# A change to a kernel

A Trainium2 kernel in raw Bass. Each change is traced through the code before it is run; then its result is given, and at the end why.

## The inputs

From the reference program:

~~~python
kernel_name = 'mk_xattn_ffn_d1_seqx_r4_3c2c3c'
~~~

The reference program's inputs, by name, type and shape:

~~~text
x: float32 [16, 256, 256]
ctx_1024: float32 [16, 256, 256]
L0_xattn_ifgate_w: float32 [16, 768]
L0_xattn_ifgate_b: float32 [16]
L0_xattn_outnorm_w: float32 [256]
L0_ffn_w1_w: float32 [1024, 256]
L0_ffn_w1_s: float32 [1024]
L0_ffn_w2_w: float32 [1024, 256]
L0_ffn_w2_s: float32 [1024]
L0_ffn_h1_w: float32 [1024, 1024]
L0_ffn_h1_s: float32 [1024]
L0_ffn_h2_w: float32 [1024, 1024]
L0_ffn_h2_s: float32 [1024]
L0_ffn_w3_w: float32 [256, 1024]
L0_ffn_w3_s: float32 [256]
~~~

## The kernel

This version passes the check below. Parts that the changes do not touch are left out, as marked.

~~~python
from contextlib import ExitStack
import numpy as np
import concourse.bass as bass
from concourse import mybir
ALU = mybir.AluOpType
ACT = mybir.ActivationFunctionType
AX = mybir.AxisListType
F32 = mybir.dt.float32
F32R = mybir.dt.float32r
BF16 = mybir.dt.bfloat16
I32 = mybir.dt.int32
P = 128
BATCH, SEQ, DIM = 16, 256, 256
HEADS, DH = 8, 32
HID = 1024
TILES = SEQ // P
CH = DIM // P
KH = HID // P
ROWGRP = P // DH
DV = DH + 1
# ... lines 21 to 27 left out
W = 2
PAIRS = BATCH // W
NT = W * SEQ
Q = W * TILES
BH = W * HEADS
UNIT = 1024
# ... lines 34 to 37 left out
UNIT_W3 = UNIT_H2 + KH
UNITS = UNIT_W3 + KH * DIM // UNIT
COLS = UNITS * UNIT
# ... lines 41 to 45 left out
ROW_G, ROW_FLOOR, ROW_CHUNK = 0, 32, 64
ROWS = ROW_CHUNK + BH
GATE_COLS = ROW_FLOOR + BH
COMPARED_BEFORE_LAST = 6
RSQRT_STEPS = 11
NORM_STEPS = 3 + RSQRT_STEPS
# ... lines 52 to 54 left out
RESIDUAL_STEPS = 3
# ... lines 56 to 58 left out
def build(nc, x, x_t, ctx_tok, ctx_t, gate_w, gate_b, outnorm_w, w_cols, scales, w3_s, out):
    with ExitStack() as stack:
        def sb(name, shape, dt=F32):
# ... lines 62 to 71 stand in the diff
        z2_hi, z2_lo = h_hi[1][:, 0:CH], h_lo[1][:, 0:CH]
        decay = sb("decay", [P, BH * SEQ])
# ... lines 74 to 76 left out
        xs = [sb(f"xs{n}", [P, Q, DIM]) for n in range(2)]
        z = sb("z", [P, Q, DIM])
        zT_buf = sb("zT", [P, CH, NT])
# ... lines 80 to 83 left out
        num = sb("num", [P, Q * HEADS * DV])
        cols = sb("cols", [P, TILES, ROWS])
        e_cols = sb("e_cols", [P, TILES, 2, BH])
        floor = sb("floor", [P, W, TILES, HEADS])
        k_wt = num[:, 0:W * HEADS * DH].rearrange("p (b h d) -> p b h d", b=W, d=DH)
# ... lines 89 to 99 stand in the diff
        head_mask = sb("head_mask", [P, CH, ROWGRP, DV])
        gw = sb("gw", [P, 2 * CH, STRIP])
        gates_in = sb("gates_in", [GATE_COLS, SEQ])
        scl = sb("scl", [P, 4, KH])
        gb_in = sb("gb_in", [GATE_COLS, 1])
        gb = sb("gb", [GATE_COLS, 1])
# ... lines 106 to 112 stand in the diff
        inexact = sb("inexact", [P, UNITS])
        inexact_sum = sb("inexact_sum", [P, 1])
        general = sb("general", [1, 1], I32)
        ones = sb("ones", [P, 1])
        ps_f = stack.enter_context(nc.psum_tensor("ps_f", [P, 4, NT], F32))
        ps_a = stack.enter_context(nc.psum_tensor("ps_a", [P, 4, NT], F32))
        s_alone = sem("s_alone")
# ... lines 120 to 123 left out
        s_w3s = sem("s_w3s")
# ... lines 125 to 162 left out
        s_inexact_all = sem("s_inexact_all")
# ... lines 164 to 177 stand in the diff
        s_zT = sem("s_zT")
        s_zTe = sem("s_zTe")
# ... lines 180 to 202 left out
        s_near = sem("s_near")
# ... lines 204 to 210 stand in the diff
        s_z2hi = sem("s_z2hi")
        s_z2lo = sem("s_z2lo")
# ... lines 213 to 219 left out
        s_gelu = sem("s_gelu")
# ... lines 221 to 232 stand in the diff
            return work[:, 0:CH] if first(j) else zT_buf[:]
        def ctxT(j):
            return work[:, CH:2 * CH] if first(j) else ctxT_buf[:]
        def moment_spread(k):
            per_token = z[:].rearrange("p q d -> p (q d)").rearrange("p (k t q) -> p k q t", k=2, q=Q)[:, k]
            return per_token.rearrange("p (o q) t -> p o q t", o=1).to_broadcast([P, CH, Q, P])
        def by_tile(a):
            return a.rearrange("p c (q t) -> p c q t", q=Q)
# ... lines 241 to 247 left out
        rows_out = ps_a[:, 2, SEQ:SEQ + TILES * ROWS]
# ... lines 249 to 263 left out
        def value_out(j, b, t):
            if first(j):
                return (ps_f if b else ps_a)[:, 2 + t, 0:HEADS * DV]
# ... lines 267 to 272 stand in the diff
            if not (isinstance(value, int) and value <= 0):
                eng.wait_ge(semaphore, value)
        def score_tiles(b):
            return decay[:, b * HEADS * SEQ:(b + 1) * HEADS * SEQ].rearrange("p (c r n) -> p c r n", c=CH, r=ROWGRP)
        def decay_of(b, h, t):
            at = ((b * HEADS + h) * TILES + t) * P
# ... lines 279 to 289 left out
        def if_general(eng, path, flag=None):
            with eng.If((load_general(eng) if flag is None else flag) != 0):
                with eng.Fori(0, PAIRS) as i:
                    path(i)
        block = stack.enter_context(nc.Block())
# ... lines 295 to 316 stand in the diff
            def load_ctxT(j):
                reuse(sp, s_qk, W * j if j > 1 else 0)
# ... lines 319 to 323 left out
            def load_x(j):
                reuse(sp, s_out, 16 * (j - 1))
                sp.dma_start(xs[j % 2][:], x[j]).then_inc(s_xin[j % 2], 16)
            def sort_gates(j):
# ... lines 328 to 336 left out
                for k, r0 in enumerate((ROW_G, ROW_FLOOR)):
                    for b in range(W):
                        at = slice(r0 + b * HEADS, r0 + (b + 1) * HEADS)
# ... lines 340 to 346 left out
            def spread_max(j):
# ... lines 348 to 353 left out
                for b in range(W):
                    part = slice(b * HEADS, (b + 1) * HEADS)
                    sp.dma_start(decay[:, b * HEADS * SEQ:(b + 1) * HEADS * SEQ].rearrange("p (h t) -> p h t", h=HEADS),
# ... lines 357 to 375 stand in the diff
                else:
                    sp.wait_ge(s_inexact, n - RAW + 1)
                sp.dma_start(raw(n), w_cols[:, n * UNIT:(n + 1) * UNIT]).then_inc(s_raw[n % RAW], 16)
            sp.dma_start(xs[0][:, 0:TILES], x[0][:, 0:TILES]).then_inc(s_x_first[0], 16)
# ... lines 380 to 385 left out
            sp.dma_start(gain_b[:], outnorm_w.to_broadcast([P, DIM])).then_inc(s_gain, 16)
            sp.dma_start(scl[:], scales).then_inc(s_scl, 16)
# ... lines 388 to 395 stand in the diff
                if j < PAIRS and j > 1:
                    load_x(j)
# ... lines 398 to 415 stand in the diff
                    store_last(i)
# ... lines 417 to 434 stand in the diff
                        sp.wait_ge(s_mm, 2 * KH * g + q - 2 * STAGE + 1)
                    sp.sem_inc(s_alone, 1)
                    sp.dma_start(stage[:, q % STAGE * UNIT:(q % STAGE + 1) * UNIT], w_cols[:, u * UNIT:(u + 1) * UNIT])\
# ... lines 438 to 444 stand in the diff
        @block.gpsimd
        def _(pool):
            pool.memset(gb_in[:], 0.0).then_inc(s_gb0, 1)
            def load_weights(loads):
                for n in loads:
                    layer, units = LOADS[n]
                    start = sum(u for _, u in LOADS[:n]) * UNIT
                    part = slice(start, start + units * UNIT)
                    pool.dma_start(wgt[:, part], w_cols[:, part]).then_inc(s_wgt[layer], 16)
            def place_gate_weights():
# ... lines 455 to 457 left out
                src = gw_in.rearrange("p c (k g) -> p c k g", k=2)
                pool.tensor_copy(dst[:, 0:CH], src[:, 0:CH]).then_inc(s_gw_plain, 1)
                pool.tensor_tensor(dst[:, CH:2 * CH], src[:, CH:2 * CH], src[:, 2 * CH:3 * CH], ALU.add).then_inc(s_gw_plain, 1)
            def place_sorted_gate_weights():
# ... lines 462 to 465 left out
                pool.tensor_tensor(gw[:, CH:2 * CH, 0:2 * HEADS], gw_in[:, CH:2 * CH], gw_in[:, 2 * CH:3 * CH], ALU.add).then_inc(s_gw_whole, 1)
# ... lines 467 to 473 stand in the diff
                last.then_inc(s_kwt, 1)
            def first_gain():
# ... lines 476 to 478 left out
                for q, ready in enumerate((s_near_first, s_num_first, s_near, s_num)):
                    if q == TILES:
                        pool.wait_ge(s_floored, 1)
                    pool.wait_ge(ready, 1)
                    src = heads.rearrange("p (q h) e -> p q h e", q=Q)[:, q, :, 0:DH]
# ... lines 484 to 518 left out
        def _(act):
# ... lines 520 to 597 left out
            def keep_keys_part():
                act.wait_ge(s_keys_part, 1)
                act.activation(keys_part, gate_of(1)[0:GATE_COLS], ACT.Copy).then_inc(s_keys_kept, 1)
            def centre_first():
                act.wait_ge(s_mean, 1)
                for q in CENTRED:
                    act.activation(z2[:, q], x1_first(q), ACT.Identity, bias=minus_mean[:, q:q + 1]).then_inc(s_centred, 1)
            def scale_first():
                act.wait_ge(s_norm_root, 1)
# ... lines 607 to 621 stand in the diff
                act.activation(work[:, m % 2], ps_f[:, bank], ACT.Silu, scale=scl[:, 0, m:m + 1]).then_inc(s_silu, 1)
            def hi_1(i, m):
                act.wait_ge(s_hf, KH * i + m + 1)
                act.activation(h_hi[0][:, m], work[:, 2 + m % 2], ACT.Copy).then_inc(s_hi1, 1)
            def gelu(i, layer, m):
# ... lines 627 to 632 left out
                act.activation(work[:, m % GELU], ps_f[:, (turn_of(i) + m) % 4], ACT.Gelu,
                               scale=scl[:, 2 + layer, m:m + 1]).then_inc(s_gelu, 1)
                act.wait_ge(s_gelu, n + 1)
                act.activation(h_hi[1 - layer][:, m], work[:, m % GELU], ACT.Copy).then_inc(s_hi, 1)
            def batch(i, a_stage, g_stage):
                j, g = i + 1, i + 2
                for m in range(KH):
# ... lines 640 to 647 stand in the diff
                    for b in range(W):
# ... lines 649 to 653 left out
                for m in range(KH):
                    gelu(i, 1, m)
                    if g_stage and m == 2:
                        take_gate_strips(g)
# ... lines 658 to 667 stand in the diff
            root(0, nw[:, 1, 0:Q], nw[:, 0, 0:Q], nw[:, 3, 0:Q])
# ... lines 669 to 690 left out
            softplus(1)
# ... lines 692 to 704 stand in the diff
        def _(dve):
            count = {}
            def link(chain, base, ins):
                count[chain] = count.get(chain, 0) + 1
                ins.then_inc(chain, 1)
                dve.wait_ge(chain, base + count[chain])
# ... lines 711 to 755 left out
            def norm_rsqrt(chain, j):
                rsqrt(chain, NORM_STEPS * j - NORM_STEPS, nw, Q)
                assert count[chain] == NORM_STEPS
            def norm_apply(j, src, dst, done):
                for q in range(Q):
                    last = dve.tensor_scalar(dst[:, q], src[:, q], mv[:, q, 0:1], nw[:, 3, q:q + 1], ALU.subtract, ALU.mult)
                last.then_inc(done, 1)
                dve.wait_ge(done, j)
            def norm_1_stats(j):
# ... lines 765 to 768 left out
                norm_stats(s_norm1, j, xs[j] if plain(j) else z)
            def norm_1_apply(j):
# ... lines 771 to 790 stand in the diff
                f = f_row
                dve.tensor_tensor_scan(f, f, f, 0.0, ALU.add, ALU.max).then_inc(s_scan, 1)
            def shift_g(j):
# ... lines 794 to 797 left out
                dve.scalar_tensor_tensor(g, g, CAP, f, ALU.mult, ALU.add).then_inc(s_scan, 1)
# ... lines 799 to 952 left out
            def residual(j):
# ... lines 954 to 956 left out
                dve.tensor_tensor(h, h, per_head, ALU.mult).then_inc(s_resid, 1)
                dve.wait_ge(s_resid, n + 1)
                split = h.rearrange("p (q h) d -> p q h d", q=Q)
                gain = gain_b[:].rearrange("p (o h d) -> p o h d", o=1, d=DH).to_broadcast([P, Q, HEADS, DH])
                dve.tensor_tensor(split, split, gain, ALU.mult).then_inc(s_resid, 1)
                dve.wait_ge(s_resid, n + 2)
                dve.wait_ge(*x_landed(j))
# ... lines 964 to 970 stand in the diff
                    dve.wait_ge(s_z2hi, 1)
# ... lines 972 to 978 stand in the diff
                dve.wait_ge(s_silu, n + 1)
# ... lines 980 to 982 left out
                dve.scalar_tensor_tensor(work[:, 2 + m % 2], ps_f[:, bank], scl[:, 1, m:m + 1], work[:, m % 2],
                                         ALU.mult, ALU.mult).then_inc(s_hf, 1)
            def lo_1(i, m):
                dve.wait_ge(s_hi1, KH * i + m + 1)
                dve.tensor_tensor(h_lo[0][:, m], work[:, 2 + m % 2], h_hi[0][:, m].bitcast(F32), ALU.subtract).then_inc(s_lo1, 1)
            def lo(i, layer, m):
                dve.wait_ge(s_hi, 2 * KH * i + KH * layer + m + 1)
# ... lines 990 to 1029 stand in the diff
                        weights_in(dve, layer)
                dve.wait_ge(s_raw[n % RAW], 16 * (n // RAW) + 16)
                if n >= 2:
                    dve.wait_ge(s_inexact, n - 1)
                dve.scalar_tensor_tensor(marks(n), raw(n), 1.0, wgt[:, n * UNIT:(n + 1) * UNIT].bitcast(F32),
                                         ALU.mult, ALU.not_equal, accum_out=inexact[:, n:n + 1]).then_inc(s_inexact, 1)
            def sum_inexact():
                dve.wait_ge(s_inexact, UNITS)
                dve.tensor_reduce(inexact_sum[:], inexact[:], AX.X, ALU.add).then_inc(s_inexact_sum, 1)
            def batch(i, a_stage, g_stage, last=False):
# ... lines 1040 to 1051 left out
                for m in range(KH):
                    lo(i, 0, m)
                    if a_stage and m == 1:
                        weigh_scores(j, 1)
                    if g_stage and m == 3:
# ... lines 1057 to 1063 stand in the diff
                        take_far(j)
                    if g_stage and m == 6:
# ... lines 1066 to 1071 left out
                if a_stage:
                    mix_square(j)
# ... lines 1074 to 1084 stand in the diff
                    if g_stage and m == 2:
                        scan_m(g)
                    if last:
                        compare(COMPARED_BEFORE_LAST + KH + m)
                    elif a_stage and not g_stage and m >= KH - COMPARED_BEFORE_LAST:
                        compare(m - KH + COMPARED_BEFORE_LAST)
# ... lines 1091 to 1097 stand in the diff
                    finish(i)
            dve.memset(rows[:], 0.0).then_inc(s_cleared, 1)
            dve.memset(state[:, 0:2 * SEQ], 0.0).then_inc(s_cleared, 1)
# ... lines 1101 to 1103 left out
            dve.tensor_scalar(gb[:], gb_in[:], 1.0 / CAP, None, ALU.mult).then_inc(s_gb, 1)
# ... lines 1105 to 1125 left out
            scan_f(1)
# ... lines 1127 to 1144 stand in the diff
        def _(pe):
            def turn(src, to, done):
                for c in range(CH):
                    for q in range(Q):
                        last = pe.transpose(to[:, c, q * P:(q + 1) * P], src[:, q, c * P:(c + 1) * P], ident[:])
                last.then_inc(done, 1)
# ... lines 1151 to 1157 left out
            def turn_first(src, ready, half_done, done):
                for q in range(Q):
                    pe.wait_ge(ready, q + 1)
                    for c in range(CH):
# ... lines 1162 to 1170 stand in the diff
                    if first(j) and base == 0:
                        pe.wait_ge(s_zTe if c else s_zTe_first, 1)
                    for b in range(W):
                        at = slice(HEADS * (1 - b), HEADS * (1 - b) + GATE_COLS)
# ... lines 1175 to 1177 left out
            def plain_gates_keys(j):
                pe.wait_ge(s_gw_plain, 3)
                pe.wait_ge(s_ctxT[j], 16)
                if j:
                    to = gate_of(1)[0:GATE_COLS]
                    for c in range(CH):
                        for b in range(W):
                            at = slice(HEADS * (1 - b), HEADS * (1 - b) + GATE_COLS)
# ... lines 1186 to 1244 left out
            def scores(j, b):
                if b == 0:
# ... lines 1247 to 1252 stand in the diff
                else:
                    pe.wait_ge(s_smat, SMAT_STEPS * j + ROWGRP)
                for t in range(TILES):
                    for c in range(CH):
                        for r in range(ROWGRP):
                            d = slice(r * DH, (r + 1) * DH)
                            col = (c * TILES + t) * P
                            at = slice((b * TILES + t) * P, (b * TILES + t + 1) * P)
# ... lines 1261 to 1296 left out
            def read_state(j):
                pe.wait_ge(s_state, j + 1)
                for b in range(W):
                    at = slice((b * TILES + 1) * P, (b * TILES + 2) * P)
# ... lines 1301 to 1305 left out
            def columns(u, col, width, as_is):
                if as_is:
                    slot = ORDER.index(u) % STAGE
                    return stage[:, slot * UNIT + col:slot * UNIT + col + width]
                return wgt[:, u * UNIT + col:u * UNIT + col + width]
            def moving(a, as_is):
                return a.bitcast(F32) if as_is else a
# ... lines 1313 to 1319 stand in the diff
                for half, base in enumerate((UNIT_W1, UNIT_W2)):
                    if as_is and m % per == 0:
                        pe.wait_ge(*unit_landed(i - PAIRS, base + m // per))
# ... lines 1323 to 1371 left out
            def count_inexact():
                pe.wait_ge(s_inexact_sum, 1)
# ... lines 1374 to 1407 stand in the diff
                    pe.wait_ge(s_y, W * i)
                weights_in(pe, 0)
                if not first(i):
                    pe.wait_ge(s_z2lo, i + 1)
                if first(i):
                    first_swiglu()
                for m in range(1 if first(i) else 0, KH):
# ... lines 1415 to 1420 stand in the diff
                    if a_stage and m == 3:
# ... lines 1422 to 1424 left out
                        values(j, 0, 0)
                        values(j, 0, 1)
# ... lines 1427 to 1434 stand in the diff
                    if a_stage and m == 7:
                        read_state(j)
# ... lines 1437 to 1493 left out
            pe.wait_ge(s_zTe, 2)
            first_turn_z2()
            keep_clock(2, ps_a[:, 2])
# ... lines 1497 to 1503 stand in the diff
           L0_ffn_w2_s, L0_ffn_h1_w, L0_ffn_h1_s, L0_ffn_h2_w, L0_ffn_h2_s, L0_ffn_w3_w, L0_ffn_w3_s):
# ... lines 1505 to 1522 left out
    w_cols = np.ascontiguousarray(w_units.transpose(1, 0, 2).reshape(P, COLS))
    scales = np.ascontiguousarray(np.stack([np.asarray(s).reshape(KH, P) for s in
# ... lines 1525 to 1527 left out
    for k, r0 in enumerate((ROW_G, ROW_FLOOR)):
        for b in range(W):
            gate_b[r0 + b * HEADS:r0 + (b + 1) * HEADS, 0] = np.asarray(L0_xattn_ifgate_b)[k * HEADS:(k + 1) * HEADS]
# ... lines 1531 to 1541 stand in the diff
~~~

## The check

Each version is built for the chip and then run in the instruction-level simulator with its race detector on. The run must end, and the outputs must be finite and agree with the reference within bounds. A version can fail by a data race, a semaphore race, a deadlock, NaN or inf, wrong values, a read of memory that it has not written, or a refusal by the build. The simulator fills memory that was never written with NaN and refuses most reads of bytes that still belong to an earlier tile.

## Change 1, to the kernel above

~~~diff
--- before.py
+++ after.py
@@ -62,10 +62,11 @@
             return stack.enter_context(nc.sbuf_tensor(name, shape, dt))
         def sem(name):
             return stack.enter_context(nc.semaphore(name))
-        x1_kept = nc.dram_tensor("x1_kept", [PAIRS, P, Q, DIM], F32, kind="Internal").ap()
+        x1_kept = nc.dram_tensor("x1_kept", [PAIRS, P, CH, NT], F32, kind="Internal").ap()
+        z2_kept = nc.dram_tensor("z2_kept", [PAIRS, P, CH, NT], F32, kind="Internal").ap()
         m_rows = nc.dram_tensor("m_rows", [BH, SEQ], F32, kind="Internal").ap()
         gate_rows = nc.dram_tensor("gate_rows", [P, P], F32, kind="Internal").ap()
-        moment_rows = nc.dram_tensor("moment_rows", [2, P, Q], F32, kind="Internal").ap()
+        moment_rows = [nc.dram_tensor(f"moment_rows{n}", [2, P, Q], F32, kind="Internal").ap() for n in range(2)]
         wgt = sb("wgt", [P, COLS], F32R)
         h_hi = [sb(f"h_hi{n}", [P, KH, NT], F32R) for n in range(2)]
         h_lo = [sb(f"h_lo{n}", [P, KH, NT], F32R) for n in range(2)]
@@ -89,11 +90,12 @@
         heads = num[:].rearrange("p (n e) -> p n e", e=DV)
         gw_in = num[:, 512:512 + 3 * CH * 2 * HEADS].rearrange("p (c g) -> p c g", g=2 * HEADS)
         z2 = num[:, 0:Q * DIM].rearrange("p (q d) -> p q d", q=Q)
-        y_tmp = num[:, 0:Q * DIM].rearrange("p (b n) -> p b n", b=W)
-        w3s_b = sb("w3s_b", [P, DIM])
+        z2_turned = num[:, 0:Q * DIM].rearrange("p (c n) -> p c n", c=CH)
+        w3s = sb("w3s", [P, CH])
+        gw_wide = sb("gw_wide", [P, 2 * CH * 2 * ROW_FLOOR])
         ident_half = num[:, 672:672 + P // 2].bitcast(BF16)
         future_half = num[:, 736:736 + P // 2].bitcast(BF16)
-        gw_plain = w3s_b[:].rearrange("p (c g) -> p c g", g=2 * ROW_FLOOR)
+        gw_plain = gw_wide[:].rearrange("p (c g) -> p c g", g=2 * ROW_FLOOR)
         gain_b = sb("gain_b", [P, DIM])
         ident = sb("ident", [P, P])
         future = sb("future", [P, P])
@@ -106,7 +108,7 @@
         stats = sb("stats", [P, Q, 6])
         mv = sb("mv", [P, Q, 2])
         minus_mean = sb("minus_mean", [P, Q])
-        moments = sb("moments", [P, 2, Q])
+        moments = [sb(f"moments{n}", [P, 2, Q]) for n in range(2)]
         nw = sb("nw", [P, 4, Q])
         rms = sb("rms", [P, 4, Q * HEADS])
         den = sb("den", [P, 2, Q * HEADS])
@@ -164,14 +166,16 @@
         s_general = sem("s_general")
         s_unit = [sem(f"s_unit{n}") for n in range(STAGE)]
         s_x1in = sem("s_x1in")
+        s_z2in = sem("s_z2in")
+        s_z2_taken = sem("s_z2_taken")
         s_zin = sem("s_zin")
         s_xin = [sem(f"s_xin{n}") for n in range(2)]
         s_ctxT = [sem(f"s_ctxT{n}") for n in range(2)]
         s_v = sem("s_v")
         s_norm1 = sem("s_norm1")
-        s_moments = sem("s_moments")
-        s_moments_out = sem("s_moments_out")
-        s_moments_in = sem("s_moments_in")
+        s_moments = [sem(f"s_moments{n}") for n in range(2)]
+        s_moments_out = [sem(f"s_moments_out{n}") for n in range(2)]
+        s_moments_in = [sem(f"s_moments_in{n}") for n in range(2)]
         s_xT = sem("s_xT")
         s_xT_centred = sem("s_xT_centred")
         s_z = sem("s_z")
@@ -204,7 +208,11 @@
         s_num = sem("s_num")
         s_mix = sem("s_mix")
         s_resid = sem("s_resid")
+        s_x1turn = sem("s_x1turn")
+        s_x1T = sem("s_x1T")
         s_x1kept = sem("s_x1kept")
+        s_z2kept = sem("s_z2kept")
+        s_z2_centred = sem("s_z2_centred")
         s_norm2 = sem("s_norm2")
         s_z2 = sem("s_z2")
         s_z2T = sem("s_z2T")
@@ -221,12 +229,11 @@
         s_hi = sem("s_hi")
         s_lo = sem("s_lo")
         s_ymm = sem("s_ymm")
-        s_ysc = sem("s_ysc")
         s_y = sem("s_y")
         s_out = sem("s_out")
-        s_tail_scaled = sem("s_tail_scaled")
+        s_tail_ymm = sem("s_tail_ymm")
         s_tail_y = sem("s_tail_y")
-        s_tail_out = [sem(f"s_tail_out{n}") for n in range(Q - 1)]
+        s_tail_out = [sem(f"s_tail_out{n}") for n in range(CH)]
         def first(j):
             return isinstance(j, int) and j == 0
         def zT(j):
@@ -267,6 +274,8 @@
             return ps_a[:, 2 + b, 0:HEADS * DV]
         def resident(i):
             return xs[i % 2] if isinstance(i, int) else xs[0]
+        def resident_turned(i):
+            return resident(i)[:].rearrange("p q d -> p (q d)").rearrange("p (c n) -> p c n", c=CH)
         def turn_of(i):
             return 2 * i % 4 if isinstance(i, int) else 0
         def reuse(eng, semaphore, value):
@@ -295,22 +304,26 @@
         def raw(n):
             return decay[:, n % RAW * UNIT:(n % RAW + 1) * UNIT]
         def marks(n):
-            return z[:].rearrange("p q d -> p (q d)")[:, n % 2 * UNIT // 2:(n % 2 + 1) * UNIT // 2].bitcast(BF16)
+            return zT_buf[:].rearrange("p c n -> p (c n)")[:, n % 2 * UNIT // 2:(n % 2 + 1) * UNIT // 2].bitcast(BF16)
         @block.sync
         def _(sp):
             def load_z(j):
                 if j > W:
                     sp.wait_ge(s_zTe, j)
+                    sp.wait_ge(s_z2, j - W)
                 else:
                     sp.wait_ge(s_zT, j)
                 sp.dma_start(z[:], x[j]).then_inc(s_zin, 16)
-            def spread_moments(j):
-                sp.wait_ge(s_moments, j - W + 1)
-                reuse(sp, s_moments_in, 16 * (j - W))
-                sp.dma_start(moment_rows.rearrange("k p q -> p k q"), moments[:]).then_inc(s_moments_out, 16)
-                sp.wait_ge(s_moments_out, 16 * (j - W) + 16)
+            def spread_moments(n, turn):
+                rows_out = moment_rows[n]
+                sp.wait_ge(s_moments[n], turn + 1)
+                reuse(sp, s_moments_in[n], 16 * turn)
+                sp.dma_start(rows_out.rearrange("k p q -> p k q"), moments[n][:]).then_inc(s_moments_out[n], 16)
+                sp.wait_ge(s_moments_out[n], 16 * turn + 16)
+                if n:
+                    sp.wait_ge(s_zTe, min(turn + 3, PAIRS))
                 sp.dma_start(z[:].rearrange("p q d -> p (q d)"),
-                             moment_rows.rearrange("(o k) p q -> o (k p q)", o=1).to_broadcast([P, 2 * NT])).then_inc(s_moments_in, 16)
+                             rows_out.rearrange("(o k) p q -> o (k p q)", o=1).to_broadcast([P, 2 * NT])).then_inc(s_moments_in[n], 16)
             def load_xT(j):
                 sp.wait_ge(s_farmm, j)
                 sp.dma_start(zT(j), x_t[j]).then_inc(s_xT, 16)
@@ -357,19 +370,26 @@
                                  m_rows[part].rearrange("(o h) t -> o h t", o=1).to_broadcast([P, HEADS, SEQ]))\
                       .then_inc(s_mall[b], 16)
             def keep_x1(j):
-                sp.wait_ge(s_resid, RESIDUAL_STEPS * (j + 1))
-                sp.dma_start(x1_kept[j], xs[j % 2][:]).then_inc(s_x1kept, 16)
+                sp.wait_ge(s_x1T, j + 1)
+                sp.dma_start(x1_kept[j], resident_turned(j)).then_inc(s_x1kept, 16)
+            def keep_z2(j):
+                if first(j):
+                    sp.wait_ge(s_z2_taken, 1)
+                else:
+                    sp.wait_ge(s_z2, j)
+                sp.dma_start(z2_kept[j], z2_turned).then_inc(s_z2kept, 16)
             def store(i):
                 sp.wait_ge(s_y, W * (i + 1))
-                sp.dma_start(out[i], xs[i % 2][:]).then_inc(s_out, 16)
+                sp.dma_start(out[i], resident_turned(i)).then_inc(s_out, 16)
             def store_last(i):
-                for q in range(Q):
-                    b, t = q // TILES, q % TILES
-                    if t:
-                        sp.wait_ge(s_y, W * i + b + 1)
-                    else:
-                        sp.wait_ge(s_tail_y, b + 1)
-                    sp.dma_start(out[i][:, q], xs[i % 2][:, q]).then_inc(s_out if q == Q - 1 else s_tail_out[q], 16)
+                left = slice(0, SEQ)
+                sp.wait_ge(s_y, W * i + 1)
+                sp.dma_start(out[i][:, 0], resident_turned(i)[:, 0]).then_inc(s_tail_out[0], 16)
+                sp.wait_ge(s_tail_y, 1)
+                sp.dma_start(out[i][:, 1, left], resident_turned(i)[:, 1, left]).then_inc(s_tail_out[1], 16)
+                right = slice(SEQ, NT)
+                sp.wait_ge(s_y, W * i + 2)
+                sp.dma_start(out[i][:, 1, right], resident_turned(i)[:, 1, right]).then_inc(s_out, 16)
             def load_raw(n):
                 if n < RAW:
                     sp.wait_ge(s_mix, MIX_STEPS * (PAIRS - 1))
@@ -388,8 +408,9 @@
             keep_rows(1)
             spread_max(1)
             sp.wait_ge(s_gate, 2)
-            sp.dma_start(w3s_b[:], w3_s.to_broadcast([P, DIM])).then_inc(s_w3s, 16)
+            sp.dma_start(w3s[:], w3_s).then_inc(s_w3s, 16)
             load_v(1)
+            keep_z2(0)
             keep_x1(0)
             for i in range(PAIRS):
                 j, g = i + 1, i + 2
@@ -398,18 +419,22 @@
                 if g < PAIRS:
                     load_z(g)
                     load_ctxT(g)
-                    spread_moments(g)
+                    spread_moments(0, g - W)
                     load_xT(g)
                     load_v(g)
                     sort_gates(g)
                 if j < PAIRS:
+                    spread_moments(1, j - 1)
                     keep_x1(j)
                 if g < PAIRS:
                     keep_rows(g)
                     spread_max(g)
+                if j < PAIRS - 1:
+                    keep_z2(j)
                 if i == PAIRS - 2:
                     for n in range(COMPARED_BEFORE_LAST + RAW):
                         load_raw(n)
+                    keep_z2(j)
                 if i == PAIRS - 1:
                     for n in range(COMPARED_BEFORE_LAST + RAW, UNITS):
                         load_raw(n)
@@ -417,18 +442,21 @@
                 else:
                     store(i)
             flag = load_general(sp)
-            for n in range(Q - 1):
+            for n in range(CH):
                 sp.wait_ge(s_tail_out[n], 16)
             sp.wait_ge(s_x1kept, 16 * PAIRS)
+            sp.wait_ge(s_z2kept, 16 * PAIRS)
             sp.wait_ge(s_out, 16 * PAIRS)
             def general_path(i):
                 g = PAIRS + i
                 sp.wait_ge(s_out, 16 * g)
                 sp.sem_inc(s_alone, 1)
-                sp.dma_start(xs[0][:], x1_kept[bass.ds(i, 1)].rearrange("b p q d -> (b p) q d")).then_inc(s_x1in, 16)
+                sp.dma_start(resident_turned(0), x1_kept[bass.ds(i, 1)].rearrange("b p c n -> (b p) c n")).then_inc(s_x1in, 16)
+                sp.sem_inc(s_alone, 1)
+                sp.dma_start(z2_turned, z2_kept[bass.ds(i, 1)].rearrange("b p c n -> (b p) c n")).then_inc(s_z2in, 16)
                 for q, u in enumerate(ORDER):
                     if q < STAGE:
-                        sp.wait_ge(s_ymm, Q * g)
+                        sp.wait_ge(s_ymm, CH * g)
                     elif q < 2 * STAGE:
                         sp.wait_ge(s_ab, KH * g + (KH // 2 if q < STAGE + 2 else KH))
                     else:
@@ -438,7 +466,7 @@
                       .then_inc(s_unit[q % STAGE], 16)
                 sp.wait_ge(s_y, W * g + W)
                 sp.sem_inc(s_alone, 1)
-                sp.dma_start(out[bass.ds(i, 1)].rearrange("b p q d -> (b p) q d"), xs[0][:]).then_inc(s_out, 16)
+                sp.dma_start(out[bass.ds(i, 1)].rearrange("b p c n -> (b p) c n"), resident_turned(0)).then_inc(s_out, 16)
                 sp.wait_ge(s_out, 16 * g + 16)
                 sp.sem_inc(s_alone, 1)
             if_general(sp, general_path, flag)
@@ -467,7 +495,8 @@
             def weigh_keys(j):
                 pool.wait_ge(s_ecols, j + 1)
                 pool.wait_ge(s_v, 16 * j + 16)
-                reuse(pool, s_z2T, j)
+                reuse(pool, s_z2lo, j)
+                reuse(pool, s_z2kept, 16 * j)
                 for b in range(W):
                     w = e_cols[:, 0, 1, b * HEADS:(b + 1) * HEADS].rearrange("p (h o) -> p h o", o=1).to_broadcast([P, HEADS, DH])
                     last = pool.tensor_tensor(k_wt[:, b], v_aug[:, b * TILES, :, 0:DH], w, ALU.mult)
@@ -607,15 +636,25 @@
                 for n, q in enumerate(CENTRED):
                     act.wait_ge(s_centred, n + 1)
                     act.activation(z2[:, q], z2[:, q], ACT.Copy, scale=nw[:, 3, q:q + 1]).then_inc(s_z2_scaled, 1)
-            def take_z2T(j):
+            def take_z2(j):
                 if first(j):
                     act.wait_ge(s_z2T_first, 1)
                     act.activation(z2_hi[:, 0], ps_a[:, 0], ACT.Copy).then_inc(s_z2hi_first, 1)
                     act.wait_ge(s_z2T, 1)
                     act.activation(z2_hi[:, 1], ps_a[:, 1], ACT.Copy).then_inc(s_z2hi, 1)
                     return
-                act.wait_ge(s_z2T, j + 1)
-                act.activation(z2_hi, ps_a[:, 0:CH], ACT.Copy).then_inc(s_z2hi, 1)
+                if isinstance(j, int):
+                    act.wait_ge(s_z2, j)
+                else:
+                    act.wait_ge(s_z2in, 16 * (j - PAIRS) + 16)
+                act.activation(z2_hi, z2_turned, ACT.Copy).then_inc(s_z2hi, 1)
+            def copy_first_z2():
+                act.activation(z2_turned, ps_a[:, 0:CH], ACT.Copy).then_inc(s_z2_taken, 1)
+            def take_x1T(j):
+                act.wait_ge(s_x1turn, j + 1)
+                if not first(j):
+                    act.wait_ge(s_norm2, NORM_STEPS * (j - 1) + 1)
+                act.activation(resident_turned(j), ps_a[:, 0:CH], ACT.Copy).then_inc(s_x1T, 1)
             def silu(i, m):
                 bank = (turn_of(i) + 2 * m) % 4
                 act.wait_ge(s_a, KH * i + m + 1)
@@ -640,8 +679,11 @@
                     silu(i, m)
                     if m >= 1:
                         hi_1(i, m - 1)
+                    if first(i) and m == 1:
+                        copy_first_z2()
                     if first(i) and m == 3:
                         take_cols(1)
+                        take_x1T(0)
                 hi_1(i, KH - 1)
                 if a_stage:
                     decay_cols(j)
@@ -658,10 +700,12 @@
                     if g_stage and m == 3:
                         soft_cap(g)
                         softplus(g)
+                    if a_stage and m == 4:
+                        take_x1T(j)
                     if g_stage and m == 7:
                         take_cols(g)
                 if a_stage:
-                    take_z2T(j)
+                    take_z2(j)
             act.dma_start(xs[0][:, TILES:Q], x[0][:, TILES:Q]).then_inc(s_x_first[1], 16)
             act.dma_start(ctxT(0), ctx_t[0]).then_inc(s_ctxT[0], 16)
             act.preload_act_table_set("natural_log_exp_and_others")
@@ -692,13 +736,13 @@
             root(2, nw[:, 1, 0:Q], nw[:, 0, 0:Q], nw[:, 3, 0:Q])
             centre_first()
             scale_first()
-            take_z2T(0)
+            take_z2(0)
             act.preload_act_table_set("silu_and_others")
             act.wait_ge(s_scl, 16)
             for i in range(PAIRS):
                 batch(i, i + 1 < PAIRS, i + 2 < PAIRS)
             def general_path(i):
-                take_z2T(PAIRS + i)
+                take_z2(PAIRS + i)
                 batch(PAIRS + i, False, False)
             if_general(act, general_path)
         @block.vector
@@ -771,20 +815,24 @@
                 if plain(j):
                     dve.wait_ge(s_zT, j)
                 norm_apply(j, xs[j], z, s_z)
-            def keep_moments(j):
-                reuse(dve, s_moments_out, 16 * (j - W))
-                dve.tensor_copy(moments[:, 0], mv[:, :, 0])
-                dve.tensor_copy(moments[:, 1], nw[:, 3, 0:Q]).then_inc(s_moments, 1)
+            def keep_moments(n, turn):
+                reuse(dve, s_moments_out[n], 16 * turn)
+                dve.tensor_copy(moments[n][:, 0], mv[:, :, 0])
+                dve.tensor_copy(moments[n][:, 1], nw[:, 3, 0:Q]).then_inc(s_moments[n], 1)
             def norm_in_place(j):
-                dve.wait_ge(s_moments_in, 16 * (j - W) + 16)
+                dve.wait_ge(s_moments_in[0], 16 * (j - W) + 16)
                 dve.wait_ge(s_xT, 16 * (j - W) + 16)
                 dve.tensor_tensor(by_tile(zT(j)), by_tile(zT(j)), moment_spread(0), ALU.subtract).then_inc(s_xT_centred, 1)
                 dve.wait_ge(s_xT_centred, j - W + 1)
                 dve.tensor_tensor(by_tile(zT(j)), by_tile(zT(j)), moment_spread(1), ALU.mult).then_inc(s_zTe, 1)
             def norm_2_stats(j, src):
                 norm_stats(s_norm2, j, src)
-            def norm_2_apply(j, src):
-                norm_apply(j, src, z2, s_z2)
+            def norm_2_turned(j):
+                dve.wait_ge(s_moments_in[1], 16 * (j - 1) + 16)
+                dve.wait_ge(s_x1T, j + 1)
+                dve.tensor_tensor(by_tile(z2_turned), by_tile(resident_turned(j)), moment_spread(0), ALU.subtract).then_inc(s_z2_centred, 1)
+                dve.wait_ge(s_z2_centred, j)
+                dve.tensor_tensor(by_tile(z2_turned), by_tile(z2_turned), moment_spread(1), ALU.mult).then_inc(s_z2, 1)
             def scan_f(j):
                 dve.wait_ge(s_gact, GATE_STEPS * j + GATE_STEPS)
                 n = SCAN_STEPS * j
@@ -964,7 +1012,7 @@
                 kept = xs[j % 2][:].rearrange("p q (h d) -> p (q h) d", d=DH)
                 dve.tensor_tensor(kept, h, kept, ALU.add).then_inc(s_resid, 1)
                 dve.wait_ge(s_resid, n + 3)
-            def take_z2T(j):
+            def take_z2(j):
                 if first(j):
                     dve.wait_ge(s_z2hi_first, 1)
                     dve.tensor_tensor(z2_lo[:, 0], ps_a[:, 0], z2_hi[:, 0].bitcast(F32), ALU.subtract).then_inc(s_z2lo_first, 1)
@@ -972,7 +1020,7 @@
                     dve.tensor_tensor(z2_lo[:, 1], ps_a[:, 1], z2_hi[:, 1].bitcast(F32), ALU.subtract).then_inc(s_z2lo, 1)
                     return
                 dve.wait_ge(s_z2hi, j + 1)
-                dve.tensor_tensor(z2_lo, ps_a[:, 0:CH], z2_hi.bitcast(F32), ALU.subtract).then_inc(s_z2lo, 1)
+                dve.tensor_tensor(z2_lo, z2_turned, z2_hi.bitcast(F32), ALU.subtract).then_inc(s_z2lo, 1)
             def swiglu(i, m):
                 n = KH * i + m
                 bank = (turn_of(i) + 2 * m + 1) % 4
@@ -990,40 +1038,31 @@
                 dve.tensor_tensor(h_lo[1 - layer][:, m], work[:, m % GELU], h_hi[1 - layer][:, m].bitcast(F32),
                                   ALU.subtract).then_inc(s_lo, 1)
             def finish(i):
-                kept = resident(i)[:].rearrange("p (b t) d -> p b (t d)", b=W)
-                scale = w3s_b[:].rearrange("p (o d) -> p o d", o=1).to_broadcast([P, TILES, DIM])
+                kept = resident_turned(i)
                 if first(i):
                     dve.wait_ge(s_w3s, 16)
-                for b in range(W):
-                    dve.wait_ge(s_ymm, Q * i + W * TILES - W + b + 1)
-                    bank = (turn_of(i) + b) % 4
-                    dve.tensor_tensor(y_tmp[:, b].rearrange("p (t d) -> p t d", t=TILES),
-                                      ps_f[:, bank].rearrange("p (t d) -> p t d", t=TILES), scale, ALU.mult).then_inc(s_ysc, 1)
                 if isinstance(i, int):
                     dve.wait_ge(s_x1kept, 16 * i + 16)
-                for b in range(W):
-                    dve.wait_ge(s_ysc, W * i + b + 1)
-                    dve.tensor_tensor(kept[:, b], y_tmp[:, b], kept[:, b], ALU.add).then_inc(s_y, 1)
+                else:
+                    dve.wait_ge(s_x1in, 16 * (i - PAIRS) + 16)
+                for c in range(CH):
+                    dve.wait_ge(s_ymm, CH * i + c + 1)
+                    dve.scalar_tensor_tensor(kept[:, c], ps_f[:, (turn_of(i) + c) % 4], w3s[:, c:c + 1], kept[:, c],
+                                             ALU.mult, ALU.add).then_inc(s_y, 1)
             def decide():
                 dve.wait_ge(s_inexact_all, 1)
                 dve.tensor_scalar(general[:], ps_a[0:1, 0, 0:1], 0.0, None, ALU.is_gt).then_inc(s_general, 1)
             def finish_last(i):
-                for q in range(Q):
-                    b, t = q // TILES, q % TILES
-                    at, bank = slice(t * DIM, (t + 1) * DIM), (turn_of(i) + q) % 4
-                    dve.wait_ge(s_ymm, Q * i + q + 1)
-                    if q == TILES:
+                kept = resident_turned(i)
+                dve.wait_ge(s_x1kept, 16 * i + 16)
+                for n, (ready, count, c, at, done) in enumerate(((s_ymm, CH * i + 1, 0, slice(0, NT), s_y),
+                                                                 (s_tail_ymm, 1, 1, slice(0, SEQ), s_tail_y),
+                                                                 (s_ymm, CH * i + 2, 1, slice(SEQ, NT), s_y))):
+                    dve.wait_ge(ready, count)
+                    if n == 1:
                         decide()
-                    scaled = dve.tensor_tensor(y_tmp[:, b, at], ps_f[:, bank, 0:DIM], w3s_b[:], ALU.mult)
-                    if t:
-                        scaled.then_inc(s_ysc, 1)
-                        dve.wait_ge(s_ysc, W * i + b + 1)
-                    else:
-                        scaled.then_inc(s_tail_scaled, 1)
-                        dve.wait_ge(s_tail_scaled, b + 1)
-                        dve.wait_ge(s_x1kept, 16 * i + 16)
-                    kept = resident(i)[:, q]
-                    dve.tensor_tensor(kept, y_tmp[:, b, at], kept, ALU.add).then_inc(s_y if t else s_tail_y, 1)
+                    dve.scalar_tensor_tensor(kept[:, c, at], ps_f[:, (turn_of(i) + n) % 4, at], w3s[:, c:c + 1], kept[:, c, at],
+                                             ALU.mult, ALU.add).then_inc(done, 1)
             def compare(n):
                 if n == 0:
                     for layer in range(LAYERS):
@@ -1057,7 +1096,7 @@
                         norm_1_stats(g)
                     if g_stage and m == 4:
                         norm_rsqrt(s_norm1, g)
-                        keep_moments(g)
+                        keep_moments(0, g - W)
                     if a_stage and m == 5:
                         take_state(j)
                     if a_stage and m == 6:
@@ -1074,11 +1113,12 @@
                     mix_rsqrt(j)
                     residual(j)
                     norm_2_stats(j, xs[j % 2])
+                    norm_rsqrt(s_norm2, j)
+                    keep_moments(1, j - 1)
                 for m in range(KH):
                     lo(i, 1, m)
-                    if a_stage and m == 1:
-                        norm_rsqrt(s_norm2, j)
-                        norm_2_apply(j, xs[j % 2])
+                    if a_stage and m == 5:
+                        norm_2_turned(j)
                     if g_stage and m == 1:
                         scan_f(g)
                         shift_g(g)
@@ -1091,7 +1131,7 @@
                 if last:
                     sum_inexact()
                 if a_stage:
-                    take_z2T(j)
+                    take_z2(j)
                 if last:
                     finish_last(i)
                 else:
@@ -1127,18 +1167,14 @@
             first_norm_2_apply()
             shift_g(1)
             running_max(1)
-            take_z2T(0)
+            take_z2(0)
             offsets(1)
             dve.wait_ge(s_scl, 16)
             for i in range(PAIRS):
                 batch(i, i + 1 < PAIRS, i + 2 < PAIRS, last=i == PAIRS - 1)
             def general_path(i):
                 g = PAIRS + i
-                dve.wait_ge(s_x1in, 16 * i + 16)
-                norm_2_stats(g, xs[0])
-                norm_rsqrt(s_norm2, g)
-                norm_2_apply(g, xs[0])
-                take_z2T(g)
+                take_z2(g)
                 batch(g, False, False)
             if_general(dve, general_path)
         @block.tensor
@@ -1162,9 +1198,12 @@
                         last = pe.transpose(ps_a[:, c, q * P:(q + 1) * P], src[:, q, c * P:(c + 1) * P], ident[:])
                         if q == Q - 1:
                             last.then_inc(done if c else half_done, 1)
-            def turn_z2(j):
-                pe.wait_ge(s_z2, j)
-                turn(z2, ps_a[:, 0:CH], s_z2T)
+            def turn_x1(j):
+                pe.wait_ge(s_resid, RESIDUAL_STEPS * (j + 1))
+                if first(j):
+                    pe.wait_ge(s_z2_taken, 1)
+                    pe.wait_ge(s_z2lo, 1)
+                turn(resident(j), ps_a[:, 0:CH], s_x1turn)
             def plain_gates(j, source, base):
                 to = gate_of(j)[0:GATE_COLS]
                 for c in range(CH):
@@ -1247,6 +1286,7 @@
                     pe.wait_ge(s_zTe, j + 1)
                     pe.wait_ge(s_cols, j + 1)
                     reuse(pe, s_z2lo, j)
+                    reuse(pe, s_x1T, j)
                     reuse(pe, s_num, j)
                 elif first(j):
                     pe.wait_ge(s_exp, EXP_STEPS)
@@ -1313,7 +1353,7 @@
             def swiglu(i, m, as_is):
                 bank = (turn_of(i) + 2 * m) % 4
                 if m == 1:
-                    reuse(pe, s_ysc, W * i)
+                    reuse(pe, s_y, W * i)
                 if m >= 2:
                     pe.wait_ge(s_hf, KH * i + m - 1)
                 per = KH // N_W1
@@ -1374,34 +1414,29 @@
                 pe.matmul(ps_a[0:1, 0, 0:1], inexact_sum[:], ones[:], start=True, stop=True).then_inc(s_inexact_all, 1)
             def project(i, as_is, final):
                 per = UNIT // DIM
-                def part(b, t, ks):
-                    q = b * TILES + t
-                    n = q if final else b
-                    bank, col = (turn_of(i) + n) % 4, 0 if final else t * DIM
+                def part(c, n, at, ks):
                     for k in ks:
                         if as_is and k % per == 0:
                             pe.wait_ge(*unit_landed(i - PAIRS, UNIT_W3 + k // per))
                         pe.wait_ge(s_lo, 2 * KH * i + KH + max(k + 1, 5 + n))
-                        w = columns(UNIT_W3 + k // per, k % per * DIM, DIM, as_is)
-                        to = ps_f[:, bank, col:col + DIM]
-                        pe.matmul(to, moving(h_hi[0][:, k, q * P:(q + 1) * P], as_is), w, start=(k == 0), stop=False)
-                        last = pe.matmul(to, moving(h_lo[0][:, k, q * P:(q + 1) * P], as_is), w, start=False, stop=(k == KH - 1))
+                        w = columns(UNIT_W3 + k // per, k % per * DIM + c * P, P, as_is)
+                        to = ps_f[:, (turn_of(i) + n) % 4, at]
+                        pe.matmul(to, w, moving(h_hi[0][:, k, at], as_is), start=(k == 0), stop=False)
+                        last = pe.matmul(to, w, moving(h_lo[0][:, k, at], as_is), start=False, stop=(k == KH - 1))
                     return last
+                whole, left, right = slice(0, NT), slice(0, SEQ), slice(SEQ, NT)
                 if final:
-                    for t in range(TILES):
-                        part(0, t, range(KH - 1))
-                    for t in range(TILES):
-                        part(0, t, range(KH - 1, KH)).then_inc(s_ymm, 1)
+                    part(0, 0, whole, range(KH - 1))
+                    part(1, 1, left, range(KH - 1))
+                    part(0, 0, whole, range(KH - 1, KH)).then_inc(s_ymm, 1)
                     count_inexact()
-                    for t in range(TILES):
-                        part(1, t, range(KH)).then_inc(s_ymm, 1)
+                    part(1, 1, left, range(KH - 1, KH)).then_inc(s_tail_ymm, 1)
+                    part(1, 2, right, range(KH)).then_inc(s_ymm, 1)
                     return
-                for b in range(W):
-                    part(b, 0, range(KH - 1))
-                for b in range(W):
-                    part(b, 0, range(KH - 1, KH)).then_inc(s_ymm, 1)
-                for b in range(W):
-                    part(b, 1, range(KH)).then_inc(s_ymm, 1)
+                for c in range(CH):
+                    part(c, c, whole, range(KH - 1))
+                for c in range(CH):
+                    part(c, c, whole, range(KH - 1, KH)).then_inc(s_ymm, 1)
             def batch(i, a_stage, g_stage, as_is=False, last=False):
                 j, g = i + 1, i + 2
                 if as_is:
@@ -1415,6 +1450,8 @@
                     swiglu(i, m, as_is)
                     if first(i) and m == 2:
                         turn_rows(1)
+                    if first(i) and m == 3:
+                        turn_x1(0)
                     if a_stage and m == 4:
                         scores(j, 0)
                 def after_2(m):
@@ -1427,8 +1464,8 @@
                 def after_3(m):
                     if g_stage and m == 2:
                         gates(g)
-                    if a_stage and m == 7:
-                        turn_z2(j)
+                    if a_stage and m == 4:
+                        turn_x1(j)
                     if g_stage and m == 7:
                         turn_rows(g)
                 def within_2(m):
@@ -1497,7 +1534,6 @@
             for i in range(PAIRS):
                 batch(i, i + 1 < PAIRS, i + 2 < PAIRS, last=i == PAIRS - 1)
             def general_path(i):
-                turn_z2(PAIRS + i)
                 batch(PAIRS + i, False, False, as_is=True)
             if_general(pe, general_path)
 def kernel(x, ctx_1024, L0_xattn_ifgate_w, L0_xattn_ifgate_b, L0_xattn_outnorm_w, L0_ffn_w1_w, L0_ffn_w1_s, L0_ffn_w2_w,
@@ -1531,11 +1567,11 @@
     arrays = {
         "x": tok(x), "x_t": x_t, "ctx_tok": v_aug, "ctx_t": ctx_t, "gate_w": gate_w, "gate_b": gate_b,
         "outnorm_w": np.ascontiguousarray(np.asarray(L0_xattn_outnorm_w).reshape(1, DIM)),
-        "w_cols": w_cols, "scales": scales, "w3_s": np.ascontiguousarray(np.asarray(L0_ffn_w3_s).reshape(1, DIM)),
+        "w_cols": w_cols, "scales": scales, "w3_s": np.ascontiguousarray(np.asarray(L0_ffn_w3_s).reshape(CH, P).T),
     }
     nc = bacc.Bacc("TRN2", target_bir_lowering=False, num_devices=1, dynamic_dma_scratch_size=8192)
     args = {n: nc.dram_tensor(n, a.shape, F32, kind="ExternalInput").ap() for n, a in arrays.items()}
-    out = nc.dram_tensor("out", (PAIRS, P, Q, DIM), F32, kind="ExternalOutput").ap()
+    out = nc.dram_tensor("out", (PAIRS, P, CH, NT), F32, kind="ExternalOutput").ap()
     build(nc, out=out, **args)
     got = run_bass_kernel_spmd(nc, [arrays], core_ids=[0]).results[0]["out"]
-    return np.ascontiguousarray(np.asarray(got).transpose(0, 2, 1, 3).reshape(BATCH, SEQ, DIM))
+    return np.ascontiguousarray(np.asarray(got).transpose(0, 3, 2, 1).reshape(BATCH, SEQ, DIM))
~~~

### Trace

1. Hunks in order.
- DRAM: `x1_kept` becomes [PAIRS,P,CH,NT]; `z2_kept` is added; `moment_rows` is doubled.
- `num`: `z2_turned` replaces `y_tmp`. `w3s` [P,CH] and `gw_wide` replace `w3s_b`. `moments` is doubled.
- Semaphores: z2in, z2_taken, x1turn, x1T, z2kept, z2_centred and tail_ymm are added, moments sets are paired, ysc and tail_scaled go.
- `marks` moves from `z` to `zT_buf`.
- SP: `load_z`, `spread_moments(n, turn)`, `keep_x1`, `keep_z2`, stores, general loads. Pool: `weigh_keys` waits.
- ACT: `take_z2`, `copy_first_z2`, `take_x1T`. DVE: `keep_moments`, `norm_2_turned`, `take_z2`, `finish`, `finish_last`.
- PE: `turn_x1`, score waits, swapped operands in `project`. Host: scale and output layouts.

2. Buffer `z`, now written by two spreads and a load. At i=0, `load_z(2)` waits `s_zT` 2. `spread_moments(0,0)` waits `s_moments[0]` 1, set after the statistics that read z. `spread_moments(1,0)` waits `s_zTe` min(3,8)=3. Two early increments plus `norm_in_place(2)` give 3, so its reads are over. Middle, i=3: `load_z(5)` waits `s_zTe` 5 and `s_z2` 3, and `norm_2_turned(3)` raised the latter after both reads of z. Last spread, i=6, j=7, turn 6: the wait is 8, from `norm_in_place(7)`. The previous reader is `norm_2_turned(6)`; `keep_z2(6)` waited `s_z2` 6 on this same SP. All writes to z are closed.

3. DRAM and SBUF moments. The store for turn t waits `s_moments_in[n]` 16t, so the former broadcast has finished reading. DVE rewrites `moments[n]` only after `s_moments_out[n]` 16t. The two copies sit in one FIFO queue and the second carries the increment. Separate semaphores per n keep the two streams' counts apart.

4. Can `norm_2_turned(j)` read a stale x1? It waits `s_x1T` j+1. ACT raises that after `s_x1turn` j+1, and PE turned only after `s_resid` 3(j+1). ACT overwrites `xs` in place, so its old readers matter. The transposes are covered by `s_x1turn`, the statistics by `s_norm2` 14(j-1)+1. The body of `norm_stats` is left out; three chain steps besides RSQRT_STEPS fit one step for the statistics. The DMA `keep_x1` now follows `s_x1T`.

5. `z2_turned` lies in `num`, as `k_wt` does. For j=1, pool waits `s_z2lo` 1 and `s_z2kept` 16. SP stores `keep_z2(0)` after `s_z2_taken`. For j=2 it waits 32, and `keep_z2(1)` is issued at the end of SP trip 0. ACT's read of `z2_turned` precedes `s_z2hi`, DVE's precedes `s_z2lo`. At the first pair, ACT writes `num` after waiting `s_z2T` 1, when PE has read the old `z2` there.

6. Does `copy_first_z2` read banks 0 and 1 of `ps_a` beside DVE's `take_z2(0)`? Two readers in one bank and quadrant collide, by the Trainium skill's PSUM page. ACT reaches the copy after `silu(0,1)`, which waits `s_a` 2. The m=1 product needs both chunks of `z2_lo`, whose writes finish with DVE's PSUM reads. Lines inside `first_swiglu` are left out, but the product consumes those tiles. `turn_x1(0)` then waits both `s_z2_taken` and `s_z2lo`. Scores for pair 1 wait `s_x1T` 1.

7. `turn_x1(j)` at PE m=4 writes `ps_a` banks 0 and 1 earlier than `turn_z2` did. The numerators of pair j are consumed before `s_resid`. `rows_out` is bank 2 and `value_out` banks 2 and 3. The bank that `gates(g)` writes is left out, so a conflict with `gates(g)` at m=2 cannot be decided.

8. Lost wait: ACT used to write `z2_hi` = `h_hi[1]` after `s_z2T`, behind all PE reads of `h_hi[1]`. Now it waits `s_z2` j. It stands behind `gelu(i,1,7)`, whose input is the last product of that layer; PE products complete in order. The reads are therefore over. DVE follows through `s_z2hi`.

9. Deadlock at i=6? DVE `compare(0)` at m=2 waits `raw(0)`. SP issues it after `spread_moments(1,6)` and `keep_x1(7)`, so after ACT m=4. ACT `gelu(6,1,4)` needs PE product 4 and a free `work` slot; DVE has issued `lo` 0 to 2, so slot reuse at distance 2 or more suffices. `work` has four slots in the printed uses. PE product 4 needs bank 0 released by gelu 0. `turn_x1(7)` needs `s_resid`, done before the loop. The chain is open-ended. `load_raw` up to 5+RAW waits `s_inexact` 6, reached at m=7; `keep_z2(7)` waits `s_z2` 7 from m=5. For g stages, DVE m=1 waits ACT m=3, which needs no later DVE step.

10. `marks` in `zT_buf`: compares begin at DVE m=2 in batch 6. Pair 7's scores and state reads from zT have fed `residual(7)`, which DVE has finished. There is no g load then. Size: 2×512 words out of 1024.

11. `project`: `w` slices are [128,128], at `k%per*256 + c*128`; the moving part is up to 512 columns, one bank. Banks: n=0,1 whole; final n=2 right half in bank turn+2. `s_lo` waits 5, 6, 7 cover gelus 4, 5, 6 on those banks. `s_ymm` rises by 2 per pair: i=0 waits 1,2; i=7 waits 15 and 16, with `s_tail_ymm` 1 between. `s_y` ends at 16, and the stores wait 15 and 16. Removing `s_ysc` leaves m=1 waiting `s_y` 2i, after `finish` has read its banks; m=0 uses the other pair of banks.

12. New `scalar_tensor_tensor` takes one PSUM input, one SBUF input and an SBUF [P,1] scalar, and writes SBUF: legal. `w3s` is filled as `reshape(CH,P).T`, so w3s[p,c] is the scale of feature 128c+p, matching the output partition. Output column q*128+t is the token and c*128+p the feature, as transpose (0,3,2,1) gives.

13. Is `s_x1kept` ambiguous, with stores 0 and 1 both possibly pending when `finish(0)` waits 16? Mixed completions of two DMAs on one semaphore are what the Trainium skill's DMA page warns of. Here `keep_x1(1)` needs `s_x1T` 2, but nothing waits on `s_x1kept` first. The change did not create this pairing: `s_resid` 6 also followed `s_resid` 3 with no wait on `s_x1kept` between, and now the interval is longer. It stays a residual risk. `s_z2kept` has pool's wait before the next store.

14. General path: `z2_turned` is loaded after `s_out` 16g; ACT waits `s_z2in`; `finish` waits `s_x1in`. SBUF growth is about 40 bytes, and the full sum cannot be formed.

15. Weighing: no certain fault was found. The riskiest new accesses are the moment spread into `z`, closed by `sp.wait_ge(s_zTe, min(turn + 3, PAIRS))`, and the early transposes into `ps_a`, resting partly on the unseen gate bank. The forecast is a pass, with a race as the chief alternative.

Verdict before the run: it passes the check (chance of passing: 77 in 100).

### Result

The version passed the check.

## Why change 1 passed

A near version deadlocked:

~~~text
DeadlockException: Deadlock detected!
simulate(): machine quiescent with 56 timeline(s) still parked — deadlock:
  core 0 I-1763: parked on SemWait { wait: SyncWait { sync_type: semaphore, id: 225, ant_name: Some("s_lo"), wait_mode: sem_ge_imm, wait_value: Some(108), wait_reg: None }, receive_overhead_ns: 8 }
  core 0 I-364: parked on SemWait { wait: SyncWait { sync_type: semaphore, id: 212, ant_name: Some("s_z2"), wait_mode: sem_ge_imm, wait_value: Some(7), wait_reg: None }, receive_overhead_ns: 0 }
[cut]
~~~

From that version to this one:

~~~diff
--- before.py
+++ after.py
@@ -430,9 +430,10 @@
                     keep_rows(g)
                     spread_max(g)
-                if j < PAIRS:
+                if j < PAIRS - 1:
                     keep_z2(j)
                 if i == PAIRS - 2:
                     for n in range(COMPARED_BEFORE_LAST + RAW):
                         load_raw(n)
+                    keep_z2(j)
                 if i == PAIRS - 1:
                     for n in range(COMPARED_BEFORE_LAST + RAW, UNITS):
~~~

The tightest place is the order on SP in trip i=6, where j=7. DVE runs `compare(m - KH + COMPARED_BEFORE_LAST)` from m=2 and reaches `norm_2_turned(j)` only at m=5. So `compare(0)`, which waits `s_raw[0]`, stands three turns before the increment that takes `s_z2` to 7.

The near version called `keep_z2(7)` before `load_raw(0)`. SP parked on `s_z2` 7 with the raw loads still behind it, while DVE needed the first raw unit to get to m=5. The message shows the `s_z2` 7 wait. Its other wait, `s_lo` 108, fits DVE having stopped after `lo(6, 1, 2)`: 96 + 8 + 3 = 107. That DVE was parked at `compare(0)` is likely; the cut message does not print it.

Here `if j < PAIRS - 1:` skips the early call for j=7, and `keep_z2(j)` follows the `load_raw` loop. The last load of that loop waits `s_inexact` 6, which `compare(5)` raises at m=7, and no step up to there needs `keep_z2(7)`. The deciding rule comes from the code: SP meets its waits in program order, so a wait must not precede a load that the awaited engine needs first. The message shows the `s_z2` 7 side of the cycle; the pass after moving only `keep_z2(7)` behind the raw loads bears out the rest.

The trace in hindsight. The forecast was right. Step 9 decided it: it placed `compare(0)` at m=2, the `s_inexact` 6 wait of the raw loads, and the `s_z2` 7 wait of `keep_z2(7)` after them. It did not say that the opposite order would hang. 

Step 4 guessed the first chain step inside the left-out `norm_stats`, step 6 rested on left-out `first_swiglu`, and step 7 left the bank that `gates(g)` writes open. The pass clears these only for the checker. Step 13's shared `s_x1kept` count stands in the passing version too, and the check did not report it.

To carry over. When a store that waits on a late result is added to a DMA queue, list the loads behind it on that queue, and check that the engine producing the result needs none of them before it does so, above all in the trip where extra loads such as `load_raw` appear.
